# A change to a kernel

A Trainium2 kernel in raw Bass. Each change is traced through the code before it is run; then its result is given, and at the end why.

## The inputs

From the reference program:

~~~python
kernel_name = 'mk_adaln_ffn_d1_seqx_r2_2e9d1d'
~~~

The reference program's inputs, by name, type and shape:

~~~text
x: float32 [8, 512, 2048]
itok_B_0_23: int32 [8]
L0_cond_W: float32 [2048, 2048]
L0_cond_b: float32 [2048]
L0_cond_lora_As: float32 [32, 2048, 16]
L0_cond_lora_Bs: float32 [32, 16, 2048]
L0_ffn_route_w: float32 [8, 2048]
L0_ffn_A: float32 [8, 16, 2048]
L0_ffn_Bw: float32 [8, 2048, 16]
~~~

## The kernel

This version passes the check below.

~~~python
from contextlib import ExitStack
import concourse.bass as bass
from concourse import mybir
ALU = mybir.AluOpType
ACT = mybir.ActivationFunctionType
AX_X = mybir.AxisListType.X
F32 = mybir.dt.float32
F32R = mybir.dt.float32r
I32 = mybir.dt.int32
P = 128
GROUP = 32
NGROUPS = P // GROUP
def adaln_ffn(nc, xT, slot_of, W, PT, bias, loraA, loraB, BwT, outT):
    NPIECES, _, PIECE = xT.shape
    NWB, NWH, _, WO, WI = W.shape
    NB = slot_of.shape[1]
    C = NWH * WO
    NP2 = C // 2
    NQ = NPIECES // NB
    PC = C // NQ
    T = PIECE // PC
    E = 8
    R = 16
    ER = E * R
    PN = ER + E
    SCALING = 32 / R
    NSLOTS = loraA.shape[0]
    BIAS_ROW = E + R
    STACK = 3 * GROUP
    XRING = 12
    WRING = 8
    SRING = 4
    NWP = NWB * NWH
    PT_PARTS = [(0, 2), (2, 4), (4, 8), (8, 12), (12, 16)]
    NPT = len(PT_PARTS)
    OPEN = NWB // 2
    ORDER = [(blk, part) for part in range(NWH) for blk in range(OPEN)] + [
        (blk, part) for blk in range(OPEN, NWB) for part in range(NWH)]
    DONE = [max(n for n in range(NWP) if ORDER[n][0] == blk) + 1 for blk in range(NWB)]
    assert ER == P and WI == 2 * P and NWB == NP2 and NB * R == P and BIAS_ROW < GROUP
    ctx = ExitStack()
    with ctx:
        def sb(name, shape, dt=F32, scope=ctx):
            return scope.enter_context(nc.sbuf_tensor(name, shape, dt))
        def psum(name, shape):
            return ctx.enter_context(nc.psum_tensor(name, shape, F32))
        def sem(name):
            return ctx.enter_context(nc.semaphore(name))
        phase1 = ExitStack()
        w_ring = sb("w_ring", [P, WRING, WO, WI], F32, phase1)
        phase1.close()
        x_hi = sb("x_hi", [P, SRING, 2, T], F32R)
        x_lo = sb("x_lo", [P, SRING, 2, T], F32R)
        assert WRING == 2 * SRING and WO * WI == 2 * T
        x_ring = sb("x_ring", [P, XRING, PIECE])
        lb = x_ring[:, 8, :].rearrange("p (b c r) -> p b c r", b=NB, c=C)
        bw_raw = x_ring[:, 9, :]
        lb_cols = x_ring[:, 11, :].rearrange("p (c b r) -> p c b r", b=NB, c=C)
        EARLY = (8, 9, 11)
        phase1 = ExitStack()
        pt = sb("pt", [P, C, PN], F32, phase1)
        g_a = sb("g_a", [GROUP, NB, PN], F32, phase1)
        bp = sb("bp", [P, PN], F32, phase1)
        pb = sb("pb", [1, PN], F32, phase1)
        warm = sb("warm", [P, T], mybir.dt.bfloat16, phase1)
        ones = sb("ones", [P, 1], F32, phase1)
        beats0 = sb("beats0", [P, E, R], F32, phase1)
        phase1.close()
        e_top = sb("e_top", [2 * GROUP, T])
        e_two = sb("e_two", [2 * GROUP, T])
        e_odd = sb("e_odd", [GROUP, T])
        e_sum = sb("e_sum", [GROUP, T])
        wh_hi = [sb(f"wh_hi{i}", [P, T], F32R) for i in range(2)]
        wh_lo = [sb(f"wh_lo{i}", [P, T], F32R) for i in range(2)]
        wh = sb("wh", [P, T])
        assert C * PN + NB * PN + 2 * PN + P + 1 + T // 2 <= 9 * T, "the second lot covers the first"
        pb_sum = [sb(f"pb_sum{i}", [P, PN]) for i in range(2)]
        bias_sb = sb("bias_sb", [P, C])
        m_hi = sb("m_hi", [P, C, ER], F32R)
        m_lo = sb("m_lo", [P, C, ER], F32R)
        ext = [sb(f"ext{i}", [P, C, GROUP]) for i in range(2)]
        la = sb("la", [P, NB, C, R])
        bw_hi = sb("bw_hi", [P, C * P], F32R)
        bw_lo = sb("bw_lo", [P, C * P], F32R)
        g_st = sb("g_st", [STACK, NB, 3, ER], F32R)
        g_h, g_own, g_rival = g_a[:, :, E:PN], g_a[:, :, 0:E].unsqueeze(3).broadcast_to([GROUP, NB, E, R]), (
            g_a[:, :, 0:E].unsqueeze(2).broadcast_to([GROUP, NB, R, E]))
        G_PARTS = ((0, g_h, lambda ap: ap), (1, g_own, lambda ap: ap.rearrange("p b (e r) -> p b e r", e=E)),
                   (2, g_rival, lambda ap: ap.rearrange("p b (r e) -> p b r e", e=E)))
        e_bias = sb("e_bias", [2 * GROUP, 1])
        e_st = sb("e_st", [STACK, T], F32R)
        slots = sb("slots", [1, NB], I32)
        beats = sb("beats", [P, ER], F32R)
        all_beaten = sb("all_beaten", [P, 1])
        ahead = sb("ahead", [P, T], F32R)
        bank_e = psum("bank_e", [P, T])
        bank_h = psum("bank_h", [P, T])
        bank_r = psum("bank_r", [P, T])
        bank_l = psum("bank_l", [P, T])
        bank_out = [psum(f"bank_out{i}", [P, 2, T]) for i in range(2)]
        d_slots, d_bias, d_bw, d_lb, d_la0, d_la = (sem(n) for n in ("d_slots", "d_bias", "d_bw", "d_lb", "d_la0", "d_la"))
        d_pt = [sem(f"d_pt{i}") for i in range(NPT)]
        d_w_first = sem("d_w_first")
        d_w = [sem(f"d_w{i}") for i in range(WRING)]
        d_x = [sem(f"d_x{i}") for i in range(XRING)]
        d_out = [sem(f"d_out{i}") for i in range(XRING)]
        d_last = sem("d_last")
        d_g = sem("d_g")
        g_zero, g_const, g_lb, g_ext = sem("g_zero"), sem("g_const"), sem("g_lb"), sem("g_ext")
        t_pb, t_bp, t_w = (sem(n) for n in ("t_pb", "t_bp", "t_w"))
        t_ext, t_main, t_log, t_rival, t_stack, t_count, t_out = (
            sem(n) for n in ("t_ext", "t_main", "t_log", "t_rival", "t_stack", "t_count", "t_out"))
        a_beats, a_bp, a_ghi, a_bw, a_m = (sem(n) for n in ("a_beats", "a_bp", "a_ghi", "a_bw", "a_m"))
        a_xhi, a_top, a_odd, a_ehi, a_log, a_wh = (sem(n) for n in ("a_xhi", "a_top", "a_odd", "a_ehi", "a_log", "a_wh"))
        v_warm, v_pb, v_glo, v_bw, v_m, v_xlo, v_two, v_sum, v_elo, v_ahead, v_w, v_wh, v_whlo, v_out = (
            sem(n) for n in ("v_warm", "v_pb", "v_glo", "v_bw", "v_m", "v_xlo", "v_two", "v_sum", "v_elo", "v_ahead", "v_w", "v_wh", "v_whlo", "v_out"))
        UNITS = [(b, 0, T) for b in range(NB - 1)] + [(NB - 1, t, T // 2) for t in (0, T // 2)]
        NU = len(UNITS)
        HELD = [2] * (NU - 1) + [3]
        def x_landed(eng, k):
            eng.wait_ge(d_x[k % XRING], 16 * (k // XRING + 1))
        def x_piece(u, j):
            b, t0, nt = UNITS[u]
            return NQ * b + (C * t0 + 2 * nt * j) // PIECE
        def x_pair(u, j):
            nt = UNITS[u][2]
            at = 2 * nt * j % PIECE
            return x_ring[:, x_piece(u, j) % XRING, at:at + 2 * nt].rearrange("p (c t) -> p c t", c=2)
        WARM_UP = 6
        BW_AT = 19
        BP_AT = 20
        EHI_AT, ELO_AT = 1, 1
        LOG_AT, COPY_AT, AHEAD_AT, COUNT_AT, W_AT = 3, 4, 5, 6, 7
        CONSTS = 1 + (2 + E - 1) + 1 + (E - 1) + 1
        def w_banks(blk):
            if blk == 2:
                return [(bank_e, 4, 1), (bank_h, 5, 1)]
            if blk == 3:
                return [(bank_r, 6, 1), (bank_l, 7, 1)]
            return [(bank_out[blk % 2], 2 * blk, 2)]
        M_LOTS = [sum(len(w_banks(b)) for b in range(blk + 1)) for blk in range(NWB)]
        def out_banks(u, j):
            nt = UNITS[u][2]
            if nt == T:
                return bank_out[j % 2][:, :, :]
            return bank_out[j // 2 % 2][:, j % 2, :].rearrange("p (i t) -> p i t", i=2)
        def pairs_added(u, j):
            if UNITS[u][2] == T:
                return NP2 * u + j - 1
            if UNITS[u - 1][2] == T and j < 4:
                return NP2 * u - 1 + j // 2
            return NP2 * u + j - 3
        def store_pair(eng, u, j):
            nt = UNITS[u][2]
            at = 2 * nt * j % PIECE
            k = x_piece(u, j)
            eng.wait_ge(v_out, NP2 * u + j + 1)
            eng.dma_start(outT[k, :, at:at + 2 * nt], x_ring[:, k % XRING, at:at + 2 * nt]).then_inc(d_last, 16)
        block = ctx.enter_context(nc.Block())
        @block.sync
        def _(sp):
            def load_w(n):
                if n >= WRING:
                    sp.wait_ge(t_w, n - WRING + 1)
                blk, part = ORDER[n]
                if n == 0:
                    sp.dma_start(w_ring[:, 0, 0:WO // 2, :], W[blk, part, :, 0:WO // 2, :]).then_inc(d_w_first, 16)
                    sp.dma_start(w_ring[:, 0, WO // 2:WO, :], W[blk, part, :, WO // 2:WO, :]).then_inc(d_w[0], 16)
                else:
                    sp.dma_start(w_ring[:, n % WRING, :, :], W[blk, part]).then_inc(d_w[n % WRING], 16)
            def load_x(k):
                slot = k % XRING
                if k >= XRING:
                    sp.wait_ge(d_out[slot], 16 * (k // XRING))
                elif slot in EARLY:
                    sp.wait_ge(t_bp, 1)
                    sp.wait_ge(v_bw, 1)
                sp.dma_start(x_ring[:, slot, :], xT[k]).then_inc(d_x[slot], 16)
            def store(k):
                sp.wait_ge(v_out, (k + 1) * (PC // 2))
                sp.dma_start(outT[k], x_ring[:, k % XRING, :]).then_inc(d_out[k % XRING], 16)
            for n in range(NWP):
                load_w(n)
                if n in (1, 3, 5):
                    k = 2 + n // 2
                    c0, c1 = PT_PARTS[k]
                    sp.dma_start(pt[:, c0:c1, :], PT[:, c0:c1, :]).then_inc(d_pt[k], 16)
                if n == 7:
                    sp.dma_start(bias_sb[:, :], bias).then_inc(d_bias, 16)
                if n == BW_AT:
                    sp.dma_start(bw_raw, BwT).then_inc(d_bw, 16)
                if n >= NWP - 4 * NQ and n % 4 == 3:
                    load_x((n - NWP + 4 * NQ) // 4)
            for k in range(NQ, XRING):
                load_x(k)
            LAG = 2
            LAST = NPIECES - NQ
            for k in range(LAST):
                store(k)
                if k >= LAG and k - LAG + XRING < NPIECES:
                    load_x(k - LAG + XRING)
            for u in range(NB - 1, NU):
                for j in range(NP2):
                    if u < NU - 1 or j % 2 == 0:
                        store_pair(sp, u, j)
            for s in range(XRING):
                sp.wait_ge(d_out[s], 16 * len(range(s, LAST, XRING)))
            sp.wait_ge(d_last, 16 * NP2 * (NU - NB + 1))
        @block.gpsimd
        def _(pool):
            zeroed = (e_bias[:, :], g_a[:, :, :], ext[0][:, :, :], ext[1][:, :, :])
            for t in zeroed:
                pool.memset(t, 0.0).then_inc(g_zero, 1)
            pool.memset(ones[:, :], 1.0).then_inc(g_const, 1)
            pool.memset(beats0[:, :, :], 1.0).then_inc(g_zero, 1)
            pool.memset(all_beaten[:, :], -0.5).then_inc(g_zero, 1)
            pool.wait_ge(g_zero, len(zeroed) + 2)
            def select(ap, keep, value, base, pattern, channel=1):
                pool.affine_select(out=ap, in_=ap, compare_op=keep, fill=value, base=base,
                                   pattern=pattern, channel_multiplier=channel).then_inc(g_const, 1)
            select(e_bias[:, :], ALU.not_equal, 1.0, -BIAS_ROW, [[0, 1]])
            select(g_a[:, :, 0:E], ALU.not_equal, 1.0, 0, [[0, NB], [-1, E]])
            select(beats0[:, :, :], ALU.is_ge, 0.0, 0, [[-R, E], [0, R]])
            pool.wait_ge(g_const, 4)
            select(beats0[:, :, :], ALU.is_ge, 0.0, -1, [[R + 1, E], [0, R]], -1)
            for e in range(1, E):
                pool.wait_ge(g_const, 4 + e)
                select(beats0[:, 0:e, :], ALU.not_equal, -1.0, -R * e, [[-1, e], [0, R]])
            for e in range(1, E):
                if e >= 2:
                    pool.wait_ge(g_const, 4 + E + e - 1)
                select(all_beaten[:, :], ALU.is_ge, e - 0.5, R * e - 1, [[0, 1]], -1)
            pool.wait_ge(d_lb, 16 * NB)
            pool.tensor_copy(lb_cols, lb.rearrange("p b c r -> p c b r")).then_inc(g_lb, 1)
            def load_ext(u):
                if u == 2:
                    pool.wait_ge(d_la, 16 * (NB - 2))
                if u >= 2:
                    pool.wait_ge(t_ext, u - 1)
                pool.tensor_copy(ext[u % 2][:, :, E:E + R], la[:, UNITS[u][0], :, :]).then_inc(g_ext, 1)
            pool.wait_ge(d_la0, 16 * 2)
            for u in range(NU):
                load_ext(u)
        @block.scalar
        def _(act):
            for k in range(2):
                c0, c1 = PT_PARTS[k]
                act.dma_start(pt[:, c0:c1, :], PT[:, c0:c1, :]).then_inc(d_pt[k], 16)
            act.dma_start(slots[:, :], slot_of).then_inc(d_slots, 16)
            act.wait_ge(d_slots, 16)
            slot = [act.value_load(slots[0:1, b:b + 1], min_val=0, max_val=NSLOTS - 1) for b in range(NB)]
            def load_a(b0, b1):
                for b in range(b0, b1):
                    act.dma_start(la[:, b, :, :].rearrange("p c r -> p (c r)"),
                                  loraA[bass.ds(slot[b], 1), :, :].rearrange("s p n -> p (s n)")).then_inc(
                                      d_la0 if b < 2 else d_la, 16)
            def copy(out, in_, done):
                act.activation(out, in_, ACT.Copy).then_inc(done, 1)
            def m_block(n):
                act.wait_ge(t_w, DONE[n])
                for bank, c, k in w_banks(n):
                    sums = bank[:, :, 0:PN] if k == 2 else bank[:, 0:PN].unsqueeze(1)
                    copy(m_hi[:, c:c + k, :], sums[:, :, E:PN], a_m)
                    for i in range(2):
                        copy(ext[i][:, c:c + k, 0:E], sums[:, :, 0:E], a_m)
            def split_hi(u, j):
                b, _, nt = UNITS[u]
                g = NP2 * u + j
                if u == 0 and j < SRING:
                    act.wait_ge(t_w, NWP - WRING + j + 1)
                elif g >= SRING:
                    act.wait_ge(t_main, g - SRING + 1)
                x_landed(act, x_piece(u, j))
                copy(x_hi[:, g % SRING, :, 0:nt], x_pair(u, j), a_xhi)
            act.wait_ge(g_const, CONSTS)
            copy(beats[:, :], beats0[:, :, :].rearrange("p e r -> p (e r)"), a_beats)
            for n in range(NWB):
                if n == 0:
                    act.wait_ge(t_w, 2)
                    for b in range(NB):
                        act.dma_start(lb[:, b, :, :].rearrange("p c r -> p (c r)"),
                                      loraB[bass.ds(slot[b], 1), :, :].rearrange("s p n -> p (s n)")).then_inc(d_lb, 16)
                    load_a(0, 2)
                if n == BP_AT // NWH:
                    act.wait_ge(t_bp, 1)
                    act.activation(bp[:, :], bank_l[:, 0:PN], ACT.Copy, scale=float(SCALING)).then_inc(a_bp, 1)
                    act.wait_ge(t_pb, 1)
                    copy(pb[:, :], bank_r[0:1, 0:PN], a_bp)
                    act.wait_ge(a_bp, 2)
                    for b in range(NB):
                        act.dma_start(g_a[E:E + R, b, :], bp[b * R:(b + 1) * R, :]).then_inc(d_g, 16)
                    act.dma_start(g_a[BIAS_ROW:BIAS_ROW + 1, :, :], pb[:, :].unsqueeze(1).broadcast_to([1, NB, PN])).then_inc(d_g, 16)
                    load_a(2, NB)
                if n == NWB - 2:
                    act.wait_ge(d_g, 16 * (NB + 1))
                    for k, part, form in G_PARTS:
                        for i in range(2):
                            copy(form(g_st[i * GROUP:(i + 1) * GROUP, :, k, :]), part, a_ghi)
                if n == NWB - 3:
                    act.wait_ge(d_bw, 16)
                    copy(bw_hi[:, :], bw_raw, a_bw)
                if n == NWB - 1:
                    for j in range(SRING):
                        split_hi(0, j)
                m_block(n)
            for u, (b, _, nt) in enumerate(UNITS):
                act.wait_ge(t_ext, u + 1)
                if u >= 1:
                    act.wait_ge(v_two, u)
                act.activation(e_top[:, 0:nt], bank_e[2 * GROUP:4 * GROUP, 0:nt], ACT.Identity,
                               bias=e_bias[:, 0:1]).then_inc(a_top, 1)
                for j in range(NP2):
                    if j == 0:
                        act.wait_ge(v_two, u + 1)
                        if u >= 1:
                            act.wait_ge(v_sum, u)
                        copy(e_odd[:, 0:nt], e_two[GROUP:2 * GROUP, 0:nt], a_odd)
                    if j == EHI_AT:
                        act.wait_ge(v_sum, u + 1)
                        if u >= 1:
                            act.wait_ge(t_stack, u)
                        copy(e_st[0:GROUP, 0:nt], e_sum[:, 0:nt], a_ehi)
                        copy(e_st[2 * GROUP:3 * GROUP, 0:nt], e_sum[:, 0:nt], a_ehi)
                    if j == COPY_AT:
                        act.wait_ge(t_log, u + 1)
                        if u >= 1:
                            act.wait_ge(v_whlo, u)
                        copy(wh[:, 0:nt], bank_l[:, 0:nt], a_log)
                    if j < SRING:
                        split_hi(u, SRING + j)
                    elif u + 1 < NU:
                        split_hi(u + 1, j - SRING)
                act.wait_ge(v_wh, u + 1)
                if u >= 2:
                    act.wait_ge(t_out, NP2 * (u - 1))
                copy(wh_hi[u % 2][:, 0:nt], wh[:, 0:nt], a_wh)
            for j in range(1, NP2, 2):
                store_pair(act, NU - 1, j)
        @block.vector
        def _(dve):
            def sub(out, a, b, done):
                dve.tensor_tensor(out, a, b, ALU.subtract).then_inc(done, 1)
            def m_block(n):
                for i, (bank, c, k) in enumerate(w_banks(n)):
                    sums = bank[:, :, 0:PN] if k == 2 else bank[:, 0:PN].unsqueeze(1)
                    dve.wait_ge(a_m, 3 * (M_LOTS[n] - len(w_banks(n)) + i + 1))
                    sub(m_lo[:, c:c + k, :], sums[:, :, E:PN], m_hi[:, c:c + k, :], v_m)
            def split_lo(u, j):
                nt = UNITS[u][2]
                g = NP2 * u + j
                if u == 0 and j < SRING:
                    dve.wait_ge(t_w, NWP - SRING + j + 1)
                elif g >= SRING:
                    dve.wait_ge(t_main, g - SRING + 1)
                dve.wait_ge(a_xhi, g + 1)
                sub(x_lo[:, g % SRING, :, 0:nt], x_pair(u, j), x_hi[:, g % SRING, :, 0:nt], v_xlo)
            dve.memset(warm[:, :], 0.0).then_inc(v_warm, 1)
            dve.wait_ge(d_bias, 16)
            for c in range(C):
                for k in range(NPT):
                    if c == PT_PARTS[k][0]:
                        dve.wait_ge(d_pt[k], 16)
                if c == 0:
                    dve.tensor_scalar(pb_sum[0][:, :], pt[:, 0, :], bias_sb[:, 0:1], None, ALU.mult).then_inc(v_pb, 1)
                else:
                    dve.wait_ge(v_pb, c)
                    dve.scalar_tensor_tensor(out=pb_sum[c % 2][:, :], in0=pt[:, c, :], scalar=bias_sb[:, c:c + 1],
                                             in1=pb_sum[(c - 1) % 2][:, :], op0=ALU.mult, op1=ALU.add).then_inc(v_pb, 1)
            for n in range(NWB):
                if n == NWB - 2:
                    for k, part, form in G_PARTS:
                        dve.wait_ge(a_ghi, 2 * k + 1)
                        sub(form(g_st[2 * GROUP:3 * GROUP, :, k, :]), part, form(g_st[0:GROUP, :, k, :]), v_glo)
                if n == NWB - 3:
                    dve.wait_ge(a_bw, 1)
                    sub(bw_lo[:, :], bw_raw, bw_hi[:, :], v_bw)
                if n == NWB - 1:
                    for j in range(SRING - 1):
                        split_lo(0, j)
                m_block(n)
            def sum_two(u):
                nt = UNITS[u][2]
                dve.wait_ge(a_top, u + 1)
                if u >= 1:
                    dve.wait_ge(a_odd, u)
                dve.tensor_tensor(e_two[:, 0:nt], bank_e[0:2 * GROUP, 0:nt], e_top[:, 0:nt], ALU.add).then_inc(v_two, 1)
            def sum_all(u):
                nt = UNITS[u][2]
                dve.wait_ge(a_odd, u + 1)
                if u >= 1:
                    dve.wait_ge(a_ehi, 2 * u)
                dve.tensor_tensor(e_sum[:, 0:nt], e_two[0:GROUP, 0:nt], e_odd[:, 0:nt], ALU.add).then_inc(v_sum, 1)
            def split_e(u):
                nt = UNITS[u][2]
                dve.wait_ge(a_ehi, 2 * u + 1)
                if u >= 1:
                    dve.wait_ge(t_stack, u)
                sub(e_st[GROUP:2 * GROUP, 0:nt], e_sum[:, 0:nt], e_st[0:GROUP, 0:nt], v_elo)
            def compare(u):
                nt = UNITS[u][2]
                dve.wait_ge(a_log, u + 1)
                dve.wait_ge(t_rival, u + 1)
                if u >= 1:
                    dve.wait_ge(t_count, u)
                dve.tensor_tensor(ahead[:, 0:nt], wh[:, 0:nt], bank_r[:, 0:nt], ALU.is_gt).then_inc(v_ahead, 1)
            def weight(u):
                nt = UNITS[u][2]
                dve.wait_ge(t_count, u + 1)
                dve.scalar_tensor_tensor(out=wh[:, 0:nt], in0=bank_r[:, 0:nt], scalar=all_beaten[:, 0:1], in1=wh[:, 0:nt],
                                         op0=ALU.is_ge, op1=ALU.mult).then_inc(v_w, 1)
            def weigh(u):
                nt = UNITS[u][2]
                dve.wait_ge(t_main, NP2 * (u + 1))
                dve.wait_ge(v_w, u + 1)
                dve.tensor_tensor(wh[:, 0:nt], bank_h[:, 0:nt], wh[:, 0:nt], ALU.mult).then_inc(v_wh, 1)
            def weigh_lo(u):
                nt = UNITS[u][2]
                dve.wait_ge(a_wh, u + 1)
                sub(wh_lo[u % 2][:, 0:nt], wh[:, 0:nt], wh_hi[u % 2][:, 0:nt], v_whlo)
            def add_x(u, j):
                x = x_pair(u, j)
                dve.wait_ge(t_out, NP2 * u + j + 1)
                dve.tensor_tensor(x, out_banks(u, j), x, ALU.add).then_inc(v_out, 1)
            dve.wait_ge(g_const, CONSTS)
            split_lo(0, SRING - 1)
            for u in range(NU):
                for j in range(NP2):
                    if j == 0:
                        sum_two(u)
                        sum_all(u)
                    if j == ELO_AT:
                        split_e(u)
                    if j == AHEAD_AT:
                        compare(u)
                    if j == W_AT:
                        weight(u)
                    if j < SRING:
                        split_lo(u, SRING + j)
                    elif u + 1 < NU:
                        split_lo(u + 1, j - SRING)
                    if u >= 1 and 1 <= j <= NP2 - HELD[u]:
                        add_x(u - 1, j - 1)
                weigh(u)
                if u >= 1:
                    add_x(u - 1, NP2 - HELD[u])
                weigh_lo(u)
                if u >= 1:
                    for j in range(NP2 - HELD[u] + 1, NP2):
                        add_x(u - 1, j)
            for j in range(NP2):
                add_x(NU - 1, j)
        @block.tensor
        def _(pe):
            mm = pe.matmul
            def w_piece(n):
                blk, part = ORDER[n]
                if part == 0 and blk >= OPEN:
                    pe.wait_ge(v_m, M_LOTS[blk - OPEN if blk < OPEN + 2 else blk - 2])
                halves = ((0, WO // 2), (WO // 2, WO)) if n == 0 else ((0, WO),)
                for o0, o1 in halves:
                    if o1 == WO:
                        pe.wait_ge(d_w[n % WRING], 16 * (n // WRING + 1))
                    else:
                        pe.wait_ge(d_w_first, 16)
                    for i in range(2):
                        bank = w_banks(blk)[i][0][:, 0:PN] if len(w_banks(blk)) == 2 else w_banks(blk)[0][0][:, i, 0:PN]
                        for o in range(o0, o1):
                            k = part * WO + o
                            for p in range(NPT):
                                if blk == 0 and i == 0 and k == PT_PARTS[p][0]:
                                    pe.wait_ge(d_pt[p], 16)
                            last = mm(bank, w_ring[:, n % WRING, o, i * P:(i + 1) * P],
                                      pt[:, k, :], start=(k == 0), stop=(k == C - 1))
                last.then_inc(t_w, 1)
            pe.wait_ge(v_warm, 1)
            for _ in range(WARM_UP):
                mm(bank_h[:, :], warm[:, 0:P], warm[:, :], start=True, stop=True)
            for n in range(BP_AT):
                w_piece(n)
            pe.wait_ge(g_lb, 1)
            pe.wait_ge(v_m, M_LOTS[OPEN - 1])
            for c in range(C):
                last = mm(bank_l[:, 0:PN], lb_cols[:, c, :, :].rearrange("p b r -> p (b r)"), pt[:, c, :],
                          start=(c == 0), stop=(c == C - 1))
            last.then_inc(t_bp, 1)
            pe.wait_ge(v_pb, C)
            pe.wait_ge(g_const, CONSTS)
            mm(bank_r[0:1, 0:PN], ones[:, :], pb_sum[(C - 1) % 2][:, :], start=True, stop=True).then_inc(t_pb, 1)
            for n in range(BP_AT, NWP):
                w_piece(n)
            def out_pair(u, j):
                nt = UNITS[u][2]
                if u == 0 and j < 2:
                    pe.wait_ge(v_m, M_LOTS[-1])
                else:
                    pe.wait_ge(v_out, pairs_added(u, j))
                if u == 0 and j == 0:
                    pe.wait_ge(v_bw, 1)
                if j == 0:
                    pe.wait_ge(v_whlo, u + 1)
                hi, lo = wh_hi[u % 2][:, 0:nt], wh_lo[u % 2][:, 0:nt]
                for i in range(2):
                    o = slice((2 * j + i) * P, (2 * j + i + 1) * P)
                    out = out_banks(u, j)[:, i, :]
                    mm(out, bw_hi[:, o], hi, start=True, stop=False)
                    mm(out, bw_hi[:, o], lo, start=False, stop=False)
                    last = mm(out, bw_lo[:, o], hi, start=False, stop=True)
                last.then_inc(t_out, 1)
            pe.wait_ge(v_glo, 3)
            pe.wait_ge(a_ghi, 6)
            pe.wait_ge(a_beats, 1)
            for u, (b, _, nt) in enumerate(UNITS):
                pe.wait_ge(g_ext, u + 1)
                if u >= 1:
                    pe.wait_ge(a_top, u)
                    pe.wait_ge(v_two, u)
                for r in range(C // NGROUPS):
                    for g in range(NGROUPS):
                        c = r * NGROUPS + g
                        if c % 2 == 0 and (c == 0 or x_piece(u, c // 2) > x_piece(u, c // 2 - 1)):
                            x_landed(pe, x_piece(u, c // 2))
                        if u == 0 and c % 2 == 0:
                            pe.wait_ge(a_m, 3 * M_LOTS[c // 2])
                        last = mm(bank_e[g * GROUP:(g + 1) * GROUP, 0:nt], ext[u % 2][:, c, :], x_pair(u, c // 2)[:, c % 2, :],
                                  start=(r == 0), stop=(r == C // NGROUPS - 1))
                last.then_inc(t_ext, 1)
                if u >= 1:
                    pe.wait_ge(v_wh, u)
                else:
                    pe.wait_ge(v_m, M_LOTS[-1])
                h = bank_h[:, 0:nt]
                for j in range(NP2):
                    g = NP2 * u + j
                    pe.wait_ge(v_xlo, g + 1)
                    for i in range(2):
                        c = 2 * j + i
                        hi, lo = x_hi[:, g % SRING, i, 0:nt], x_lo[:, g % SRING, i, 0:nt]
                        mm(h, m_hi[:, c, :], hi, start=(c == 0), stop=False)
                        mm(h, m_hi[:, c, :], lo, start=False, stop=False)
                        last = mm(h, m_lo[:, c, :], hi, start=False, stop=(c == C - 1))
                    last.then_inc(t_main, 1)
                    if j == LOG_AT:
                        pe.wait_ge(a_ehi, 2 * (u + 1))
                        pe.wait_ge(v_elo, u + 1)
                        if u >= 1:
                            pe.wait_ge(a_log, u)
                            pe.wait_ge(v_w, u)
                        e_all = e_st[:, 0:nt]
                        mm(bank_l[:, 0:nt], g_st[:, b, 1, :], e_all, start=True, stop=True).then_inc(t_log, 1)
                        mm(bank_r[:, 0:nt], g_st[:, b, 2, :], e_all, start=True, stop=True).then_inc(t_rival, 1)
                        mm(h, g_st[:, b, 0, :], e_all, start=False, stop=False).then_inc(t_stack, 1)
                    if u >= 1 and 1 <= j <= NP2 - HELD[u]:
                        out_pair(u - 1, j - 1)
                    if j == COUNT_AT:
                        pe.wait_ge(v_ahead, u + 1)
                        mm(bank_r[:, 0:nt], beats[:, :], ahead[:, 0:nt], start=True, stop=True).then_inc(t_count, 1)
                if u >= 1:
                    for j in range(NP2 - HELD[u], NP2):
                        out_pair(u - 1, j)
            for j in range(NP2):
                out_pair(NU - 1, j)
def kernel(x, itok_B_0_23, L0_cond_W, L0_cond_b, L0_cond_lora_As, L0_cond_lora_Bs, L0_ffn_route_w, L0_ffn_A, L0_ffn_Bw):
    import numpy as np
    import concourse.bacc as bacc
    from concourse.bass_utils import run_bass_kernel_spmd
    x, slot_of, W, bias, loraA, loraB, route_w, A, Bw = (np.asarray(a) for a in (
        x, itok_B_0_23, L0_cond_W, L0_cond_b, L0_cond_lora_As, L0_cond_lora_Bs, L0_ffn_route_w, L0_ffn_A, L0_ffn_Bw))
    nb, t, d = x.shape
    dout, din = W.shape
    nslots, _, r = loraA.shape
    e = route_w.shape[0]
    c, pc, wblock, wo = d // P, 4, 2 * P, 4
    def pieces(a):
        whole = a[:-1].reshape(-1, P, pc * t)
        halves = a[-1].reshape(c // pc // 2, 2, P, pc, 2, t // 2).transpose(4, 0, 2, 1, 3, 5)
        return np.concatenate([whole, halves.reshape(-1, P, pc * t)])
    def unpieced(a):
        whole = a[:-(c // pc)].reshape(nb - 1, c // pc, P, pc, t)
        halves = a[-(c // pc):].reshape(2, c // pc // 2, P, 2, pc, t // 2).transpose(1, 3, 2, 4, 0, 5)
        return np.concatenate([whole, halves.reshape(1, c // pc, P, pc, t)])
    arrays = {
        "xT": pieces(x.reshape(nb, t, c // pc, pc, P).transpose(0, 2, 4, 3, 1)),
        "slot_of": slot_of.reshape(1, nb),
        "W": W.reshape(dout // (wo * P), wo, P, din // wblock, wblock).transpose(3, 0, 2, 1, 4),
        "PT": np.concatenate([route_w, A.reshape(e * r, dout)]).reshape(e * r + e, dout // P, P).transpose(2, 1, 0),
        "bias": bias.reshape(dout // P, P).T,
        "loraA": loraA.reshape(nslots, c, P, r).transpose(0, 2, 1, 3).reshape(nslots, P, c * r),
        "loraB": loraB.reshape(nslots, r, dout // P, P).transpose(0, 3, 2, 1).reshape(nslots, P, dout // P * r),
        "BwT": Bw.transpose(0, 2, 1).reshape(e * r, dout),
    }
    arrays = {name: np.ascontiguousarray(a) for name, a in arrays.items()}
    nc = bacc.Bacc("TRN2", target_bir_lowering=False, num_devices=1)
    ins = [nc.dram_tensor(name, a.shape, mybir.dt.from_np(a.dtype), kind="ExternalInput").ap() for name, a in arrays.items()]
    outT = nc.dram_tensor("outT", arrays["xT"].shape, F32, kind="ExternalOutput").ap()
    adaln_ffn(nc, *ins, outT)
    got = run_bass_kernel_spmd(nc, [arrays], core_ids=[0]).results[0]["outT"]
    return np.ascontiguousarray(unpieced(got).transpose(0, 4, 1, 3, 2).reshape(nb, t, d))
~~~

## The check

Each version is built for the chip and then run in the instruction-level simulator with its race detector on. The run must end, and the outputs must be finite and agree with the reference within bounds. A version can fail by a data race, a semaphore race, a deadlock, NaN or inf, wrong values, a read of memory that it has not written, or a refusal by the build. The simulator fills memory that was never written with NaN and refuses most reads of bytes that still belong to an earlier tile. The race detector takes semaphore waits and drains, with what follows from them, as order. Queue order serves between TensorE's matmuls and transposes, except in the row-tile case below; on another engine it does not order a compute instruction's write after an earlier compute instruction's read, whatever the distance. It also counts as data races, when nothing orders them, two engines on one PSUM bank and 32-partition quadrant, reads included; two matmuls from different row tiles of one tiling mode into one bank and quadrant; and two Pool instructions in which different Q7 cores both read or both write the same 16 partitions, the cores being counted from each operand's start partition. A wait on an engine's compute instruction covers its earlier compute instructions. Most reads of SBUF or PSUM bytes last written under another tensor's name are refused, padding included.

## Change 1, to the kernel above

~~~diff
--- before.py
+++ after.py
@@ -150,6 +150,13 @@
             if UNITS[u - 1][2] == T and j < 4:
                 return NP2 * u - 1 + j // 2
             return NP2 * u + j - 3
+        def store_single(eng, i):
+            u, j = NU - 1, NP2 - 1
+            nt = UNITS[u][2]
+            at = 2 * nt * j % PIECE + i * nt
+            k = x_piece(u, j)
+            eng.wait_ge(v_out, NP2 * NU - 1 + i + 1)
+            eng.dma_start(outT[k, :, at:at + nt], x_ring[:, k % XRING, at:at + nt]).then_inc(d_last, 16)
         def store_pair(eng, u, j):
             nt = UNITS[u][2]
             at = 2 * nt * j % PIECE
@@ -203,9 +210,10 @@
                 for j in range(NP2):
                     if u < NU - 1 or j % 2 == 0:
                         store_pair(sp, u, j)
+            store_single(sp, 1)
             for s in range(XRING):
                 sp.wait_ge(d_out[s], 16 * len(range(s, LAST, XRING)))
-            sp.wait_ge(d_last, 16 * NP2 * (NU - NB + 1))
+            sp.wait_ge(d_last, 16 * (NP2 * (NU - NB + 1) + 1))
         @block.gpsimd
         def _(pool):
             zeroed = (e_bias[:, :], g_a[:, :, :], ext[0][:, :, :], ext[1][:, :, :])
@@ -334,8 +342,9 @@
                 if u >= 2:
                     act.wait_ge(t_out, NP2 * (u - 1))
                 copy(wh_hi[u % 2][:, 0:nt], wh[:, 0:nt], a_wh)
-            for j in range(1, NP2, 2):
+            for j in range(1, NP2 - 1, 2):
                 store_pair(act, NU - 1, j)
+            store_single(act, 0)
         @block.vector
         def _(dve):
             def sub(out, a, b, done):
@@ -447,8 +456,12 @@
                 if u >= 1:
                     for j in range(NP2 - HELD[u] + 1, NP2):
                         add_x(u - 1, j)
-            for j in range(NP2):
+            for j in range(NP2 - 1):
                 add_x(NU - 1, j)
+            for i in range(2):
+                x = x_pair(NU - 1, NP2 - 1)[:, i, :]
+                dve.wait_ge(t_out, NP2 * NU - 1 + i + 1)
+                dve.tensor_tensor(x, out_banks(NU - 1, NP2 - 1)[:, i, :], x, ALU.add).then_inc(v_out, 1)
         @block.tensor
         def _(pe):
             mm = pe.matmul
@@ -505,7 +518,8 @@
                     mm(out, bw_hi[:, o], hi, start=True, stop=False)
                     mm(out, bw_hi[:, o], lo, start=False, stop=False)
                     last = mm(out, bw_lo[:, o], hi, start=False, stop=True)
-                last.then_inc(t_out, 1)
+                    if i == 1 or (u == NU - 1 and j == NP2 - 1):
+                        last.then_inc(t_out, 1)
             pe.wait_ge(v_glo, 3)
             pe.wait_ge(a_ghi, 6)
             pe.wait_ge(a_beats, 1)
~~~

### Trace

1. The diff, in order.
 - Hunk 1 adds `store_single(eng, i)`. It waits on `v_out`, stores one 256-column half of the last pair from `x_ring`, and increments `d_last`.
 - Hunk 2: the sync queue issues `store_single(sp, 1)`, and its final `d_last` threshold grows by 16.
 - Hunk 3: the scalar queue's closing loop stops before `j = 7` and then issues `store_single(act, 0)`.
 - Hunk 4: the vector queue adds the last pair as two single adds. Each waits on `t_out`, reads one half of `out_banks(NU - 1, NP2 - 1)`, writes `x_ring` and increments `v_out`.
 - Hunk 5: the tensor queue's `t_out` increment moves inside the `i` loop. It fires at `i == 1` for every pair, and at `i == 0` as well for the last pair.

2. Sizes. `PT_PARTS` ends at 16, so C = 16 and NP2 = 8. `NB * R == P` with R = 16 gives NB = 8. `PC` is C // NQ, and the host sets pc = 4, so NQ = 4. WO = 4 and WI = 256, and `WO * WI == 2 * T` gives T = 512. PIECE is then 2048 columns. UNITS holds seven whole units (0 to 6) and two halves (7 and 8) of nt = 256, so NU = 9.

3. Does `store_single` address the right bytes? For u = 8, j = 7, nt = 256, `2 * nt * j` is 3584, and 3584 mod 2048 is 1536. Half 0 covers columns 1536 to 1791 and half 1 covers 1792 to 2047. `x_piece(8, 7)` is 28 + (16*256 + 3584) // 2048 = 28 + 3 = 31, so the slot is 31 % 12 = 7. `x_pair` slices 1536 to 2047 and splits it with c = 2, so its index `i` names the same 256 columns. The two halves together equal the old store of this pair.

4. Do the `t_out` counts agree? Pairs before the last number 71, each with one increment, at `i == 1`. The last pair raises the count to 72 after its `i = 0` matmuls and to 73 after `i = 1`. The vector waits are `NP2 * NU - 1 + i + 1`, that is 72 and 73. Other waiters ask at most 71 in `add_x`, and on the scalar queue `NP2 * (u - 1)` = 56 at u = 8. Only TensorE increments the semaphore, and its matmuls complete in program order. The numbers agree.

5. Do the `v_out` counts agree? The loop `range(NP2 - 1)` for unit 8 leaves 71 after j = 6; the two singles make 72 and 73. `store_single(act, 0)` waits for 72 and `store_single(sp, 1)` for 73. Pair stores of unit 8 wait for 64 + j + 1, at most 71 now that j = 7 is gone. Each store follows the add that wrote its bytes.

6. Does the final drain match? Stores on `d_last`: sync has 8 pairs of unit 7, 4 even pairs of unit 8 and one single, 13 in all. Scalar has j = 1, 3, 5 and one single, 4 in all. The total is 17, so the count is 272. The wait is 16 * (8 * (9 - 8 + 1) + 1) = 16 * 17 = 272. The wait asks for the whole total, so no subset of increments can meet it early.

7. Which PSUM does each half of the last pair occupy? Because nt is not T, `out_banks(8, 7)` returns `bank_out[j // 2 % 2][:, j % 2, :].rearrange("p (i t) -> p i t", i=2)`. With j = 7 that is `bank_out[1][:, 1, :]`, a row of 512 fp32 values. This is 2048 bytes, exactly one PSUM bank. Half `i = 0` is columns 0 to 255 and half `i = 1` is columns 256 to 511 of that one bank, over all 128 partitions. In a whole unit the index `i` would pick a separate bank, but unit 8 is a half unit.

8. Is TensorE still writing that bank when VectorE reads half 0? On TensorE the last pair runs `mm(out, bw_hi[:, o], hi, start=True, stop=False)` and two more for `i = 0`, the third raising `t_out` to 72. It goes straight to three matmuls for `i = 1`. The only waits in `out_pair` stand before the `i` loop: `pe.wait_ge(v_out, pairs_added(u, j))`, here 64 + 7 - 3 = 68. Nothing between the halves waits for the vector queue.

9. On VectorE the first single add is released by `dve.wait_ge(t_out, NP2 * NU - 1 + i + 1)` at 72. It then reads `out_banks(NU - 1, NP2 - 1)[:, i, :]` with `i = 0`: columns 0 to 255 of the bank that TensorE is filling at columns 256 to 511. The count of 72 covers the `i = 0` matmuls only. The `i = 1` matmuls have no wait on this read, and the read has no wait on them. Disjoint columns do not help: the Trainium skill's PSUM page says two engines on one bank and 32-partition quadrant collide whichever columns they touch, and that guarding goes by bank and quadrant. All four quadrants are shared here. In the old code the single increment came after `i = 1`, so the add waited for both halves.

10. Could the second add have the same trouble? It waits for 73, the last matmul of the kernel, so no TensorE work remains in the bank. The neighbouring pair j = 6 uses `bank_out[1][:, 0, :]`, the other bank of that tensor, so its add at `t_out` of 71 does not touch the bank of j = 7.

11. Does the `start=True` of `i = 1` damage half 0? It clears the written bits of the whole bank, but half 0's accumulation is already complete and data are not cleared. That closes any worry over values.

12. Are the new operands legal? The add takes one PSUM and one SBUF input with 256 columns each and writes fp32 to SBUF, the same kind of operands as `add_x`. The first single's write of `x_ring` columns 1536 to 1791 and the scalar store of them are ordered by `v_out` of 72; the second single writes other columns, so that store meets no conflict. No space is added, and no wait forms a cycle.

13. Weighing. Counts, addresses and the drain are consistent, and values would be right in order of arithmetic. The fault is step 9: VectorE's read of half 0 and TensorE's matmuls into half 1 share one bank and its four quadrants with no order between them. The missing order is in the program itself, so it holds on every schedule, and the race detector counts it. The forecast is a data race on `bank_out1`, a PSUM bank conflict.

Verdict before the run: it fails with a data race (chance of passing: 4 in 100).

### Result

The version failed with a data race.

~~~text
PsumBankConflict: PSUM bank conflict (core 0): DVE READ(bank_out1) and the earlier PE WRITE(bank_out1) both use PSUM bank 7, partitions 0-31, and nothing orders them: the earlier instruction is PE instruction #1323 and engine DVE is only synchronized with PE instructions through #1320.
Prior Instruction I-3165 :  PE Matmult out=[dt.float32@bank_out1_set+768:[[1024, 128], [1, 256]]] in=[dt.float32r@wh_hi0_set:[[512, 128], [1, 256]], dt.float32r@bw_lo_set+1920:[[2048, 128], [1, 128]]] start_tensor_calc=False stop_tensor_calc=True tile_size=(128, 128) tile_position=(0, 0)  update:S[t_out]++1
Current Instruction I-1517 : DVE TensorTensor wait:S[t_out]>=72 out=[dt.float32@x_ring_set+15872:[[24576, 128], [1, 256]]] in=[dt.float32@bank_out1_set+512:[[1024, 128], [1, 256]], dt.float32@x_ring_set+15872:[[24576, 128], [1, 256]]] op=AluOpType.add  update:S[v_out]++1
~~~

## Trying a fix

Step 9 found this. Bank 7 is `bank_out1` from +512: the DVE read at +512, released by `t_out` at 72, covers PE through #1320, while #1323 writes half 1 at +768. The halves need separate banks; `bank_h` is idle by then, so half 1 can go there.

~~~diff
--- before.py
+++ after.py
@@ -462,5 +462,6 @@
                 x = x_pair(NU - 1, NP2 - 1)[:, i, :]
                 dve.wait_ge(t_out, NP2 * NU - 1 + i + 1)
-                dve.tensor_tensor(x, out_banks(NU - 1, NP2 - 1)[:, i, :], x, ALU.add).then_inc(v_out, 1)
+                sums = bank_h[:, 0:T // 2] if i == 1 else out_banks(NU - 1, NP2 - 1)[:, i, :]
+                dve.tensor_tensor(x, sums, x, ALU.add).then_inc(v_out, 1)
         @block.tensor
         def _(pe):
@@ -515,5 +516,5 @@
                 for i in range(2):
                     o = slice((2 * j + i) * P, (2 * j + i + 1) * P)
-                    out = out_banks(u, j)[:, i, :]
+                    out = bank_h[:, 0:nt] if u == NU - 1 and j == NP2 - 1 and i == 1 else out_banks(u, j)[:, i, :]
                     mm(out, bw_hi[:, o], hi, start=True, stop=False)
                     mm(out, bw_hi[:, o], lo, start=False, stop=False)
~~~

Half 0 stays in `bank_out1` while TensorE fills `bank_h`, so the early add shares no bank with those matmuls. The new risk is reusing `bank_h`: its last reader is `weigh(8)`, and `out_pair(8, 0)` waits for `v_whlo` at 9, from a later DVE instruction. The second add waits for 73. Both operands stay 128 by 256, and no count, space total or wait changes, so a pass is very likely. Chance of passing: 96 in 100.

The patched version passed the check.

The run confirms the repair on every count the check makes, though the patched version was not run on a chip. The patch cures the fault: half 1 goes to another PSUM bank, so the first add and the later matmuls share none. It adds no wait, and keeps the split increment, both single adds and both single stores. It gives up only the use of one bank for the whole last pair. No printed line shows another place to mend.

## Why change 1 failed

The deciding rule is a conflict per PSUM bank and 32-partition quadrant, whichever columns are touched. It stands in the Trainium skill's PSUM page. Before the change, `last.then_inc(t_out, 1)` came after both halves of a pair, so no add could start while TensorE still wrote that bank.

A chip could give an error and wrong results if the accesses overlap (not run): the page reports `PSUM_COLLISION` and mostly wrong data for colliding reads.

The trace in hindsight. The forecast was right. Steps 7, 8 and 9 decided it, and they hold: one bank for both halves, no wait between them, and a count of 72 that "covers the `i = 0` matmuls only". Recounting gives piece 31, slot 7, column 1536, the waits 72 and 73, and a drain of 17 * 16 = 272. The message's `x_ring_set+15872` equals 7 * 2048 + 1536. The first run stopped at the first add, so its message did not settle the second add, the store counts or the drain. The patched version keeps those counts and passed, which bears out steps 4, 5 and 6.

To carry over. When a semaphore increment is split so that a reader may start on part of a matmul result, check that the remaining matmuls write another PSUM bank or other quadrants, or that a wait orders them and the reader; without that order, disjoint columns of one bank and quadrant still conflict.
